# A change to a kernel

A Trainium2 kernel in raw Bass. Each change is traced through the code before it is run; then its result is given, and at the end why.

## The inputs

From the reference program:

~~~python
kernel_name = 'mk_flamingo_gated_d4_seqx_r8_5355d6'
~~~

The reference program's inputs, by name, type and shape:

~~~text
x: float32 [2, 256, 512]
ctx_4096: float32 [2, 512, 512]
g_xattn: float32 [4]
g_ffn: float32 [4]
L0_xattn_Wq: float32 [512, 4096]
L0_xattn_Wk: float32 [512, 512]
L0_xattn_Wv: float32 [512, 512]
L0_xattn_Wo: float32 [4096, 512]
L0_ffn_W_org: float32 [512, 512]
L0_ffn_lora_down: float32 [8, 512, 64]
L0_ffn_lora_up: float32 [8, 64, 512]
L0_ffn_lora_keys: float32 [8, 128]
L0_ffn_Wq: float32 [128, 512]
L1_xattn_Wq: float32 [1536, 512]
L1_xattn_Wk: float32 [384, 512]
L1_xattn_Wv: float32 [384, 512]
L1_xattn_Wo: float32 [512, 1536]
L1_ffn_route_w: float32 [8, 512]
L1_ffn_A: float32 [8, 16, 512]
L1_ffn_Bw: float32 [8, 512, 16]
L2_xattn_Wq: float32 [512, 512]
L2_xattn_Wk: float32 [512, 128]
L2_xattn_Wv: float32 [512, 128]
L2_xattn_Wo: float32 [512, 512]
L2_ffn_gate_w: float32 [1376, 512]
L2_ffn_up_w: float32 [1376, 512]
L2_ffn_down_w: float32 [512, 1376]
L2_ffn_gate_a: float32 [16, 512]
L2_ffn_gate_b: float32 [1376, 16]
L2_ffn_up_a: float32 [16, 512]
L2_ffn_up_b: float32 [1376, 16]
L2_ffn_down_a: float32 [16, 1376]
L2_ffn_down_b: float32 [512, 16]
L3_xattn_x1_scale: float32 [1]
L3_xattn_x1_zp: float32 [1]
L3_xattn_x2_scale: float32 [1]
L3_xattn_x2_zp: float32 [1]
L3_ffn_w_gate: float32 [1376, 512]
L3_ffn_w_up: float32 [1376, 512]
L3_ffn_w_down: float32 [512, 1376]
~~~

## The kernel

This version passes the check below. Parts that the changes do not touch are left out, as marked.

~~~python
from contextlib import ExitStack
import concourse.bass as bass
from concourse import mybir
ALU = mybir.AluOpType
ACT = mybir.ActivationFunctionType
AX = mybir.AxisListType
F32 = mybir.dt.float32
F32R = mybir.dt.float32r
BF16 = mybir.dt.bfloat16
U32 = mybir.dt.uint32
F8 = mybir.dt.float8e4
P = 128
D = 512
KT = D // P
B = 2
ROWS = 512
RT = ROWS // P
CTX = 512
S = CTX + ROWS // B
VT = S // P
HI, LO = 0, 1
PAIRS = ((HI, HI), (HI, LO), (LO, HI))
FH = 1376
FT = -(-FH // P)
FPAD = FT * P
# ... lines 26 to 32 left out
class Count:
    def __init__(self, sem):
        self.sem, self.n, self.it, self.per = sem, 0, None, 0
# ... lines 36 to 40 left out
    def at(self, n):
        return n if self.it is None else self.it * self.per + (self.base + n)
# ... lines 43 to 46 left out
    def wait(self, engine, n=None):
        engine.wait_ge(self.sem, self.at(self.n if n is None else n))
class Attention:
    def __init__(self, tag, heads, kv, hd, tiles, first_tile, before):
# ... lines 51 to 56 left out
        for h in range(heads):
            n = RT * h
            if h + 1 < heads:
                last[n + 1] = ("Q", h + 1, 0)
            last[n + 6], last[n + 7], last[n + 8], inner[n + 9] = [("O", h, r) for r in range(RT)]
        for u in range(1, kv):
            n = RT * self.g * u
            inner[n - 2], inner[n - 1], inner[n] = ("K", u, 0), ("K", u, 2), ("K", u, 1)
        for u in range(0, kv, 2):
            n, v, h = RT * self.g * u, [("V", u, c) for c in range(6)], self.g * u - 1
            if u == 0:
                last[0], inner[2], last[2], inner[3], last[3], inner[4] = v
            else:
                inner[n + 2], last[n + 2], inner[n + 3], inner[n + 4], last[n + 4], inner[n + 5] = v
                last[n + 3], inner[n + 6], last[n + 6], inner[n + 7] = [("O", h, r) for r in range(RT)]
                last[n + 7], inner[n + 8], last[n + 8], inner[n + 9] = [("O", h + 1, r) for r in range(RT)]
        self.tail = [("O", heads - 1, 2), ("O", heads - 1, 3)]
        for at in (inner, last):
            for n in [n for n, job in at.items() if job in self.tail]:
# ... lines 76 to 81 stand in the diff
        self.bank = {j: 7 for j in order}
        for c in range(3):
            self.bank["K", 0, c] = c
        for c in (0, 1, 3):
            self.bank["V", 0, c] = 6
        self.bank[self.tail[0]], self.bank[self.tail[1]] = 3, 6
        self.free, used = {}, {}
        for j in order[3:-2]:
            self.free[j] = used.get(self.bank[j], 0)
            used[self.bank[j]] = self.place[j]
        self.hi_place = {j: i + 1 for i, j in enumerate(j for j in order if j[0] != "O")}
        need = [(RT * h - 3, 0, ("q", h, 0)) for h in range(heads)] + [(RT * h + 6, 1, ("o", h, 0)) for h in range(heads)]
        need += [(RT * self.g * u - 3, 1, ("k", u, 0)) for u in range(kv)]
        need += [(RT * self.g * u + 2, p, ("v", u, p)) for u in range(0, kv, 2) for p in range(2)]
        self.stream = [e for *_, e in sorted(need)]
        a, b = self.stream.index(("k", 0, 0)), self.stream.index(("q", 0, 0))
        self.stream[a], self.stream[b] = self.stream[b], self.stream[a]
        self.split = {e: i + 1 for i, e in enumerate(self.stream)}
        self.amax_at, self.scale_at, self.step_at, self.load_before, self.round_after, self.store_before = (
            {} for _ in range(6))
        for i, h in enumerate(tiles):
            n = first_tile + i
            self.amax_at[RT * h + 1], self.scale_at[RT * h + 5], self.step_at[RT * h + 9] = n, n, n
            self.load_before["q", h + 2, 0], self.round_after["o", h + 2, 0], self.store_before["o", h + 4, 0] = n, n, n
# ... lines 106 to 111 left out
        self.before = before.after if before else dict.fromkeys(count, 0)
        self.after = {n: self.before[n] + count[n] for n in count}
A0 = Attention("l0", 32, 4, 128, (2, 5, 8, 11, 18, 21, 24, 27), 0, None)
A1 = Attention("l1", 16, 4, 96, (2, 5, 10), 8, A0)
def build(nc, t, out):
    with ExitStack() as ctx:
        sems = {}
        def sem(name):
            if name not in sems:
                sems[name] = ctx.enter_context(nc.semaphore(name))
            return sems[name]
        def sb(name, shape, dt=F32, scope=ctx):
            return scope.enter_context(nc.sbuf_tensor(name, shape, dt))
        ps = ctx.enter_context(nc.psum_tensor("ps", [P, 8, 512], F32))
        w3gu = nc.dram_tensor("w3gu", (2, FPAD, D), BF16, kind="Internal").ap()
        w3d = nc.dram_tensor("w3d", (D, FPAD), BF16, kind="Internal").ap()
        def bank(b, n=512, p=P):
# ... lines 129 to 145 left out
        ctxT = sb("ctxT", [P, 2, KT, B * CTX], F32R, early)
        with ExitStack() as grp:
            raw = sb("raw", [P, 2, 512], F32, grp)
# ... lines 149 to 157 left out
            with ExitStack() as g2:
                vv0 = sb("vv0", [P, 2, B * VT, 2 * A0.hd], F32R, g2)
                worg = sb("worg", [P, KT, D], F32, g2)
                fwq = sb("fwq", [P, KT, P], F32, g2)
                w3a = sb("w3a", [P, 3 * D], F32, g2)
                fkeys = sb("fkeys", [P, 8], F32, g2)
            with ExitStack() as g2:
                vv1 = sb("vv1", [P, 2, B * VT, 2 * A1.hd], F32R, g2)
                l2wkv = sb("l2wkv", [P, 2, KT, 2 * P], F32R, g2)
                l2wq = sb("l2wq", [P, 2, KT, D], F32R, g2)
            with ExitStack() as g2:
                sb("kept4", [P, 2, B * VT, 2 * A1.hd], F32, g2)
                sb("kept5", [P, KT, 2 * P], F32, g2)
                l2wkv_raw = sb("l2wkv_raw", [P, KT, 2 * P], F32, g2)
                sb("kept6", [P, KT, D], F32, g2)
                l2wq_raw = sb("l2wq_raw", [P, KT, D], F32, g2)
            spare = rows_and_turned[:].rearrange("p a c -> p (a c)")
            w3in, w3y = spare[:, 0:3 * D], spare[:, 3 * D:6 * D]
            w3amax, w3inv = spare[:, 6 * D:6 * D + 3 * NQ], spare[:, 6 * D + 3 * NQ:6 * D + 6 * NQ]
            w3scale = spare[:, 6 * D + 6 * NQ:6 * D + 6 * NQ + 3 * NQ // 2].bitcast(BF16)
            w3o = spare[:, 6 * D + 8 * NQ:6 * D + 8 * NQ + 3 * D // 2].bitcast(BF16)
            small = spare[:, 6 * D + 8 * NQ + 3 * D // 2:]
# ... lines 180 to 186 stand in the diff
            down = sb("down", [P, KT, D], F32, grp)
            up = sb("up", [P, KT, D], F32, grp)
            msum = sb("msum", [P, KT, B], F32, grp)
            qc = sb("qc", [P, B], F32, grp)
            soft = sb("soft", [B, 16], F32, grp)
            coef = sb("coef", [B, 8], F32, grp)
            coefT = sb("coefT", [8, B], F32, grp)
            member = sb("member", [8, D], F32, grp)
            spread = sb("spread", [P, KT, B], F32, grp)
            hT = sb("hT", [P, KT, ROWS], F32, grp)
        with ExitStack() as grp:
            sb("kept1", [P, 2, 512], F32, grp)
            wa = sb("wa", [P, KT, 136], F32, grp)
            wb = sb("wb", [P, D], F32, grp)
            top = sb("top", [P, RT, 1], F32, grp)
            hit = sb("hit", [P, RT, 8], F32, grp)
            order8 = sb("order8", [P, 8], F32, grp)
            best = sb("best", [P, RT, 1], F32, grp)
            wh = sb("wh", [P, RT, P], F32, grp)
            whT = sb("whT", [P, ROWS], F32, grp)
        with ExitStack() as grp:
# ... lines 208 to 212 left out
            prob2 = sb("prob2", [P, 3, 2, CTX], F32, grp)
            oT2 = sb("oT2", [P, 2, ROWS], F32, grp)
            sb("kept2", [P, 8, CTX], F32, grp)
            vaug = sb("vaug", [P, 8, L2KV, 32], F32, grp)
            rden2 = sb("rden2", [P, RT * 4], F32, grp)
            with ExitStack() as g2:
                k3T = sb("k3T", [P, L2KV, B, CTX], F32R, g2)
# ... lines 220 to 239 left out
        rowc = sb("rowc", [P, RT])
        with ExitStack() as grp:
            ctxn = sb("ctxn", [P, 2 * KT, D], F32, grp)
            fe = sb("fe", [P, D], F32, grp)
            fh = sb("fh", [P, D], F32, grp)
            f2gb3 = sb("f2gb3", [96, FT, 2, P], F32R, grp)
            f2a = sb("f2a", [P, 2, KT, 96], F32R, grp)
            f2aT = sb("f2aT", [96, ROWS], F32R, grp)
            f2db = sb("f2db", [16, D], F32, grp)
            f2daT = sb("f2daT", [16, ROWS], F32, grp)
            zeros = sb("zeros", [P, D], F32R, grp)
            f2h = sb("f2h", [P, 2, 2, D], F32R, grp)
        with ExitStack() as grp:
            q1T = sb("q1T", [P, KT, ROWS], BF16, grp)
            colc = sb("colc", [P, B, D], F32, grp)
            xqT = sb("xqT", [P, KT, ROWS], BF16, grp)
            me = sb("me", [P, FPAD], F32, grp)
            mh = sb("mh", [P, FPAD], F32, grp)
            h8 = sb("h8", [P, FPAD], F8, grp)
# ... lines 259 to 264 stand in the diff
            v.sem_inc(sem("layer_done"), 1)
        def add_to_x(r, b, gate, counter):
            nc.vector.scalar_tensor_tensor(x[:, r, :], bank(b), tg[:, gate:gate + 1], x[:, r, :],
                                           ALU.mult, ALU.add).then_inc(counter, 1)
        def ln_first_dve(v):
            v.wait_ge(sem("x_loaded"), 16)
            for r in range(RT):
                dve_seq.inc(nc.vector.bn_stats(stat[:, r, :], x[:, r, :]))
            dve_seq.wait(v)
            for r in range(RT):
                dve_seq.inc(nc.vector.bn_aggr(mv[:, r, :], stat[:, r, :]))
            dve_seq.wait(v)
            nc.vector.tensor_scalar(vare[:], mv[:, :, 1], 1e-5, None, ALU.add).then_inc(sem("ln_var"), 1)
            v.wait_ge(sem("ln_rstd"), 1)
            for r in range(RT):
                nc.vector.tensor_scalar(xn[:, r, :], x[:, r, :], mv[:, r, 0:1], rstd[:, r:r + 1],
                                        ALU.subtract, ALU.mult).then_inc(sem("rows_ready"), 1)
        def ln_row(s, r):
            return 1 + RT * (s - 1) + r + 1
# ... lines 284 to 302 left out
        def ln_first_pool(g):
            g.wait_ge(sem("ln_var"), 1)
            g.wait_ge(sem("const"), 4)
            nc.gpsimd.tensor_tensor(rstd[:], vare[:], neghalf[:], ALU.pow).then_inc(sem("ln_rstd"), 1)
# ... lines 307 to 311 left out
        TURN_BANK = {0: 4, 2: 4, 4: 4}
        def turn_row(pe, u, r):
            first = TURN_BANK.get(u, 0)
# ... lines 315 to 317 left out
            for k in range(KT):
                last = nc.tensor.transpose(ps[:, first + r, k * P:(k + 1) * P], xn[:, r, k * P:(k + 1) * P], ident[:])
# ... lines 320 to 330 left out
        def turn_act(a, u, plain=False, which=range(RT)):
            for r in which:
                a.wait_ge(sem("turned"), RT * u + r + 1)
                to = (xTf if plain else xT[:, HI])[:, :, r * P:(r + 1) * P]
                nc.scalar.activation(to, bank(TURN_BANK.get(u, 0) + r).rearrange("p (k c) -> p k c", k=KT),
                                     ACT.Copy).then_inc(sem("xT_hi"), 1)
        def turn_dve(v, u, which=range(RT)):
            for r in which:
                v.wait_ge(sem("xT_hi"), RT * u + r + 1)
                nc.vector.tensor_tensor(xT[:, LO, :, r * P:(r + 1) * P],
                                        bank(TURN_BANK.get(u, 0) + r).rearrange("p (k c) -> p k c", k=KT),
                                        xT[:, HI, :, r * P:(r + 1) * P].bitcast(F32),
                                        ALU.subtract).then_inc(sem("xT_lo"), 1)
# ... lines 344 to 348 left out
        def att_wait(engine, A, name, n):
            if A.before[name] + n > 0:
                engine.wait_ge(sem(f"att_{name}"), A.before[name] + n)
        def att_sp(sp, A, u, between=None):
            def load_weights(n):
                if n in (0, A0.stored):
# ... lines 355 to 361 left out
                down = w3d.rearrange("(k p) (f c) -> p f k c", p=P, c=P)
                sp.dma_start(gate_up[:, n],
                             w3o[:, 0:2 * D].rearrange("p (w n) -> p w n", w=2)).then_inc(sem("w3_stored"), 16)
                sp.dma_start(down[:, n],
                             w3o[:, 2 * D:3 * D].rearrange("p (k c) -> p k c", k=KT)).then_inc(sem("w3_stored"), 16)
            late = list(A.store_before.items())
            for j, entry in enumerate(A.stream):
                w, h, part = entry
                if entry in A.load_before:
                    load_weights(A.load_before[entry])
                if entry in A.store_before:
                    store_weights(A.store_before[entry])
                if A is A1 and entry == ("q", 5, 0):
                    att2_early_sp(sp, l2wkv_raw, "l2_wkv")
                if A is A1 and entry == ("o", 14, 0):
                    sp.wait_ge(sem("w3_done"), 4 * A1.stored)
                    att2_early_sp(sp, l2wq_raw, "l2_wq")
                if j >= 2:
                    att_wait(sp, A, "split", j - 1)
# ... lines 381 to 387 stand in the diff
                    sp.dma_start(to[:, 0:n], t[f"{A.tag}_wv"][h // 2][:, part * n:(part + 1) * n]).then_inc(arrived, 16)
                elif w == "q":
                    sp.dma_start(to[:, 0:KT * A.hd], t[f"{A.tag}_wq"][h]).then_inc(arrived, 16)
                else:
                    sp.dma_start(to[0:A.hd], t[f"{A.tag}_wo"][h]).then_inc(arrived, 16)
                if j == 2 and between:
                    between()
            for entry, n in late:
                if entry not in A.split:
                    store_weights(n)
        def att_pool(g, A, layer_norm):
            def round_weights(n):
                g.wait_ge(sem("w3_step"), n * 3 + 3)
                nc.gpsimd.tensor_tensor(w3turn[:], one[:], one[:], ALU.mult)
                nc.gpsimd.tensor_scalar(w3y[:], w3y[:], 6.0, -6.0, ALU.min, ALU.max).then_inc(sem("w3_done"), 1)
                g.wait_ge(sem("w3_done"), n * 4 + 1)
                nc.gpsimd.tensor_tensor(w3y[:], w3y[:], w3a[:], ALU.add).then_inc(sem("w3_done"), 1)
                g.wait_ge(sem("w3_done"), n * 4 + 2)
                if n:
                    g.wait_ge(sem("w3_stored"), n * 32)
                nc.gpsimd.tensor_tensor(w3o[:], w3y[:], w3a[:], ALU.subtract).then_inc(sem("w3_done"), 1)
                g.wait_ge(sem("w3_done"), n * 4 + 3)
                nc.gpsimd.tensor_tensor(blocks(w3o[:]), blocks(w3o[:]), per_block(w3scale[:]),
                                        ALU.mult).then_inc(sem("w3_done"), 1)
            for j, entry in enumerate(A.stream):
                w, h, part = entry
                n = KT * A.hd
                if w == "k":
                    dst, src = wk[:, :, 0:n], raw[:, j % 2, 0:n]
                    att_wait(g, A, "w_full", A.place["K", h - 1, 1] if h else 0)
                elif w == "v":
                    dst, src = wv[:, :, part * n:(part + 1) * n], raw[:, j % 2, 0:n]
                    att_wait(g, A, "w_full", A.place["V", h - 2, 5] if h else 0)
                elif w == "q":
                    dst, src = wq[:, h % 2, :, 0:n], raw[:, j % 2, 0:n]
                    att_wait(g, A, "w_full", A.place["Q", h - 2, 0] if h >= 2 else 0)
                else:
                    dst, src = wo[0:A.hd, h % 2], raw[0:A.hd, j % 2, :]
                    att_wait(g, A, "w_full", A.place["O", h - 2, RT - 1] if h >= 2 else 0)
                att_wait(g, A, f"raw{j % 2}", 16 * (j // 2 + 1))
                nc.gpsimd.tensor_tensor(dst[:, HI], src, one[0:src.shape[0], :].to_broadcast(src.shape),
                                        ALU.mult).then_inc(sem("att_split_hi"), 1)
                att_wait(g, A, "split_hi", j + 1)
                nc.gpsimd.tensor_tensor(dst[:, LO], src, dst[:, HI].bitcast(F32),
                                        ALU.subtract).then_inc(sem("att_split"), 1)
                if entry in A.round_after:
                    round_weights(A.round_after[entry])
                if A is A1 and entry == ("o", 6, 0):
# ... lines 436 to 442 stand in the diff
            return values_of[A][:, part, b * VT + 2 * j:b * VT + 2 * j + 2, :]
        def att_pe(pe, A, u):
            hd = A.hd
            vv = values_of[A]
            def wait(name, n):
                att_wait(pe, A, name, n)
            def job(what):
                kind, h, c = what
                b = A.bank[what]
# ... lines 452 to 457 stand in the diff
                                                    start=(k == 0 and (wp, xp) == PAIRS[0]),
                                                    stop=(k == KT - 1 and (wp, xp) == PAIRS[-1]))
                elif kind == "V":
                    wait("split", A.split["v", h, 1])
                    batch, j = divmod(c, 3)
                    for i in range(2):
                        for k in range(KT):
                            for xp, wp in PAIRS:
                                if j < 2:
                                    lo = batch * CTX + (2 * j + i) * P
                                    keys = ctxT[:, xp, k, lo:lo + P]
                                else:
                                    lo = batch * (ROWS // B) + i * P
                                    keys = xT[:, xp, k, lo:lo + P]
                                last = nc.tensor.matmul(ps[:, b, i * 2 * hd:(i + 1) * 2 * hd], keys,
                                                        wv[:, wp, k * 2 * hd:(k + 1) * 2 * hd],
                                                        start=(k == 0 and (xp, wp) == PAIRS[0]),
                                                        stop=(k == KT - 1 and (xp, wp) == PAIRS[-1]))
                elif kind == "Q":
                    wait("split", A.split["q", h, 0])
                    for k in range(KT):
                        for wp, xp in PAIRS:
                            last = nc.tensor.matmul(bank(b, 512, hd), wq[:, h % 2, wp, k * hd:(k + 1) * hd],
                                                    xT[:, xp, k, :], start=(k == 0 and (wp, xp) == PAIRS[0]),
                                                    stop=(k == KT - 1 and (wp, xp) == PAIRS[-1]))
                else:
                    wait("split", A.split["o", h, 0])
                    wait("oT", 2 * h + c // 2 + 1)
                    for op, wp in PAIRS:
                        last = nc.tensor.matmul(bank(b), oT[0:hd, h % 2, op, c * P:(c + 1) * P],
                                                wo[0:hd, h % 2, wp, :], start=(op, wp) == PAIRS[0],
                                                stop=(op, wp) == PAIRS[-1])
                last.then_inc(sem("att_w_full"), 1)
            def job_in_turn(what):
                wait("w", A.free[what])
                job(what)
            def scores(n):
                h, r = divmod(n, RT)
                b, group = r // 2, h // A.g
# ... lines 497 to 503 stand in the diff
                    wait("exps", n - 1)
                sc = ps[:, 2 * (n % 2):2 * (n % 2) + 2, :].rearrange("p a c -> p (a c)")
                for lo, hi in ((0, 512), (512, S)):
                    for qp, kp in PAIRS:
                        last = nc.tensor.matmul(sc[:, lo:hi], qT[0:hd, h % 2, qp, r * P:(r + 1) * P],
                                                kT[0:hd, kp, b, lo:hi], start=(qp, kp) == PAIRS[0],
                                                stop=(qp, kp) == PAIRS[-1])
                last.then_inc(sem("att_scores"), 1)
            def turn(m):
                wait("exps", m + 1)
                wait("pT", m)
                for j in range(VT):
                    last = nc.tensor.transpose(ps[:, 4 + j // 3, (j % 3) * P:(j % 3 + 1) * P],
                                               prob[:, m % 3, j * P:(j + 1) * P], ident[:])
                last.then_inc(sem("att_turned"), 1)
            def weighted(m):
                q, second = divmod(m, 2)
                b, group = q % B, q // (2 * A.g)
                if not second:
                    wait("pT", 2 * q + 2)
                    wait("oT", q)
                    if q == 0:
                        wait("w", A.place["V", 0, 3])
                    if q % (4 * A.g) < 2:
                        wait("w", A.place["V", group, 3 * b + 2])
                for j in range(3 * second, 3 * second + 3):
                    for vp, pp in PAIRS:
                        last = nc.tensor.matmul(bank(6, 256, hd),
                                                vv[:, vp, b * VT + j, group % 2 * hd:(group % 2 + 1) * hd],
                                                pT[:, q % 2, pp, j, :],
                                                start=(j == 0 and (vp, pp) == PAIRS[0]),
                                                stop=(j == VT - 1 and (vp, pp) == PAIRS[-1]))
# ... lines 536 to 553 stand in the diff
                if inner:
                    job_in_turn(inner)
                if 2 <= n < A.items + 2:
                    turn(n - 2)
                if n >= 4:
                    weighted(n - 4)
                if end:
                    job_in_turn(end)
            for what in A.tail:
                job(what)
        def projected(A, what, part):
            kind, h, c = what
            hd, b = A.hd, A.bank[what]
            if kind == "Q":
                return qT[0:hd, h % 2, part, :], bank(b, 512, hd)
            if kind == "V":
                return values_tile(A, part, h, c), bank(b, 4 * hd).rearrange("p (j d) -> p j d", j=2)
            if c < B:
                return kT[0:hd, part, c, 0:CTX], bank(b, 512, hd)
            return kT[0:hd, part, :, CTX:S], bank(b, 512, hd).rearrange("p (b q) -> p b q", b=B)
        def turned_p(m, part):
            return pT[:, (m // 2) % 2, part, :, (m % 2) * P:(m % 2 + 1) * P].rearrange("p (a j) c -> p a j c", a=2)
        def att_act(a, A, gate):
            hd = A.hd
            def wait(name, n):
                att_wait(a, A, name, n)
            def job(what):
                if what[0] == "O":
                    return
                wait("w_full", A.place[what])
                to, src = projected(A, what, HI)
                scale = {"K": 1.0, "Q": A.scale, "V": tg[:, gate:gate + 1]}[what[0]]
                nc.scalar.activation(to, src, ACT.Copy, scale=scale).then_inc(sem("att_w_hi"), 1)
            def turned(m):
# ... lines 588 to 590 left out
                nc.scalar.activation(turned_p(m, HI), ps[:, 4:6, 0:S // 2].rearrange(
# ... lines 592 to 599 left out
            for what in A.first:
                job(what)
            for n, inner, end in A.steps:
                early = inner and inner[0] != "O"
                if early:
                    if n < A.items:
                        exponentials(n)
                    job(inner)
# ... lines 608 to 611 left out
                if n >= 5 and n % 2 == 1:
# ... lines 613 to 615 left out
                    nc.scalar.activation(oT[0:hd, h % 2, HI, b * 256:(b + 1) * 256], bank(6, 256, hd),
                                         ACT.Copy).then_inc(sem("att_oT_hi"), 1)
                if end:
                    job(end)
        def att_dve(v, A, gate):
            hd = A.hd
            def wait(name, n):
                att_wait(v, A, name, n)
            def job(what):
                kind, h, c = what
                if kind == "O":
                    wait("w_full", A.place[what])
                    wait("w", A.place[what] - 1)
                    wait("rden", h + 1)
                    n = (RT * h + c) % 32
                    nc.vector.scalar_tensor_tensor(x[:, c, :], bank(A.bank[what]), rden[:, n:n + 1], x[:, c, :],
                                                   ALU.mult, ALU.add).then_inc(sem("att_w"), 1)
                    return
                wait("w_hi", A.hi_place[what])
                to, src = projected(A, what, LO)
                hi, _ = projected(A, what, HI)
                if kind == "K":
                    nc.vector.tensor_tensor(to, src, hi.bitcast(F32), ALU.subtract).then_inc(sem("att_w"), 1)
                else:
                    scale = A.scale if kind == "Q" else tg[:, gate:gate + 1]
                    nc.vector.scalar_tensor_tensor(to, src, scale, hi.bitcast(F32), ALU.mult,
                                                   ALU.subtract).then_inc(sem("att_w"), 1)
# ... lines 643 to 666 left out
            for what in A.first:
                job(what)
            for n, inner, end in A.steps:
# ... lines 670 to 674 left out
                if inner:
                    job(inner)
                if n % RT == 0 and RT <= n <= A.items:
                    wait("exps", n)
                    first = (n - RT) % 32
                    nc.vector.reciprocal(rden[:, first:first + RT],
                                         rsum[:, first:first + RT]).then_inc(sem("att_rden"), 1)
                if 2 <= n < A.items + 2:
                    m = n - 2
                    wait("pT_hi", m + 1)
                    nc.vector.tensor_tensor(turned_p(m, LO), ps[:, 4:6, 0:S // 2].rearrange(
                        "p a (j c) -> p a j c", j=3), turned_p(m, HI).bitcast(F32),
                        ALU.subtract).then_inc(sem("att_pT"), 1)
                if n >= 5 and n % 2 == 1:
# ... lines 689 to 691 left out
                    nc.vector.tensor_tensor(oT[0:hd, h % 2, LO, b * 256:(b + 1) * 256], bank(6, 256, hd),
                                            oT[0:hd, h % 2, HI, b * 256:(b + 1) * 256].bitcast(F32),
# ... lines 694 to 700 left out
                if end:
                    job(end)
            s = 1 if A is A0 else 3
            v.wait_ge(sem("w3_done"), 4 * A.stored)
            for r in range(RT):
                what = ("O", A.heads - 1, r)
                if what in A.tail:
                    job(what)
                ln_row_dve(v, s, r, sem("att_w"), A.before["w"] + A.place[what])
# ... lines 710 to 805 left out
        def mlp1_sp(sp):
            att_wait(sp, A1, "w_full", A1.place["K", A1.kv - 1, 1])
# ... lines 808 to 863 left out
        def att2_split_pool(g, w, given, name, n):
            g.wait_ge(sem(name), 16)
            nc.gpsimd.tensor_tensor(w[:, HI], given[:], one[:].unsqueeze(2).to_broadcast(given.shape),
                                    ALU.mult).then_inc(sem("l2_w_hi"), 1)
            g.wait_ge(sem("l2_w_hi"), n)
            nc.gpsimd.tensor_tensor(w[:, LO], given[:], w[:, HI].bitcast(F32), ALU.subtract).then_inc(sem("l2_w_lo"), 1)
# ... lines 870 to 893 left out
        def att2_kv_pe(pe, c):
# ... lines 895 to 898 left out
            for j in range(2):
                tile = 2 * c + j
                for k in range(KT):
                    for xp, wp in PAIRS:
                        last = nc.tensor.matmul(ps[:, KV_BANK[c], j * 256:(j + 1) * 256],
                                                ctxT[:, xp, k, tile * P:(tile + 1) * P], l2wkv[:, wp, k, :],
# ... lines 905 to 916 left out
        def att2_pe(pe):
            def query_row(r):
                pe.wait_ge(sem("xT_lo"), 2 * RT + r + 1)
# ... lines 920 to 925 left out
            def keys(i):
# ... lines 927 to 929 left out
                elif i >= 2:
# ... lines 931 to 940 left out
            def queries(g, p, before, n):
                pe.wait_ge(sem(before), n)
                turn_q(g, p).then_inc(sem("l2_q3_full"), 1)
            def shifted(g, p, before, n):
                pe.wait_ge(sem("l2_nmax"), g * N2 + (p + 1) * 2 * RT)
                pe.wait_ge(sem(before), n)
# ... lines 947 to 982 left out
            def rows(g, before, n):
                pe.wait_ge(sem("l2_o"), g + 1)
                pe.wait_ge(sem(before), n)
# ... lines 986 to 1061 left out
        def kv_part(c, lo):
            return bank(KV_BANK[c]).rearrange("p (t w n) -> p t w n", t=2, n=L2D)[:, :, lo * L2KV:(lo + 1) * L2KV, :]
# ... lines 1064 to 1173 left out
        def mx_fp6(v, out, src, q8, slot, parts):
# ... lines 1175 to 1186 left out
            for lo, hi, ready in parts:
                b = slice(lo // MXB, hi // MXB)
                step(nc.vector.scalar_tensor_tensor(blocks(q8[:, lo:hi]), blocks(src[:, lo:hi]), 2.0 ** (1 - SHIFT),
                                                    per_block(minv[:, b]), ALU.mult, ALU.mult, saturate=False))
                step(nc.vector.tensor_scalar(q8[:, lo:hi], q8[:, lo:hi], top, -top, ALU.min, ALU.max, saturate=False))
                nc.vector.tensor_tensor(blocks(out[:, lo:hi]), blocks(q8[:, lo:hi]), per_block(peak[:, b]),
                                        ALU.mult).then_inc(sem(ready), 1)
        W_COLS = {"wg": (0, 2 * D), "wd": (2 * D, 3 * D + 16)}
# ... lines 1195 to 1218 left out
        def f2_split_lo(g, part, n):
            lo, hi = W_COLS[part]
            g.wait_ge(sem(f"f2_{part}_hi"), n + 1)
            nc.gpsimd.tensor_tensor(f2w[:, n % 2, LO, lo:hi], f2raw[:, n % 3, lo:hi],
                                    f2w[:, n % 2, HI, lo:hi].bitcast(F32), ALU.subtract).then_inc(
# ... lines 1224 to 1255 left out
        def mlp2_pe(pe):
            pe.wait_ge(sem("f2_a_split"), 1)
            pe.wait_ge(sem("xT_lo"), 4 * RT)
# ... lines 1259 to 1306 left out
        def f2_split_hi(a, part, n):
            lo, hi = W_COLS[part]
# ... lines 1309 to 1314 left out
            nc.scalar.activation(f2w[:, n % 2, HI, lo:hi], f2raw[:, n % 3, lo:hi],
# ... lines 1316 to 1323 left out
        def mlp2_act(a):
            a.wait_ge(sem("f2_a"), 16)
            a.wait_ge(sem("layer_done"), 5)
            nc.scalar.activation(thrice(f2a[:, HI]), f2a_raw[:].unsqueeze(2).to_broadcast([P, KT, 3, 32]),
                                 ACT.Copy).then_inc(sem("f2_a_hi"), 1)
        def mlp2_loop_act(a):
# ... lines 1330 to 1335 left out
            for j in range(FT):
# ... lines 1337 to 1339 left out
                nc.scalar.activation(f2h[:, j % 2, HI], fh[:], ACT.Copy).then_inc(sem("f2_hi"), 1)
# ... lines 1341 to 1348 left out
        def mlp2_split_dve(v):
            v.wait_ge(sem("f2_a_hi"), 1)
            nc.vector.memset(zeros[:].bitcast(F32), 0.0)
            nc.vector.tensor_tensor(thrice(f2a[:, LO]), f2a_raw[:].unsqueeze(2).to_broadcast([P, KT, 3, 32]),
                                    thrice(f2a[:, HI]).bitcast(F32), ALU.subtract).then_inc(sem("f2_a_split"), 1)
# ... lines 1354 to 1376 left out
        def mlp2_dve(v):
# ... lines 1378 to 1380 left out
            for j in range(FT):
# ... lines 1382 to 1387 left out
                nc.vector.tensor_tensor(f2h[:, j % 2, LO], fh[:], f2h[:, j % 2, HI].bitcast(F32),
# ... lines 1389 to 1458 left out
        def mlp3_pe(pe):
# ... lines 1460 to 1465 left out
            def gate_up(r):
                pe.wait_ge(sem("m3_xT"), r + 1)
                for w in range(2):
# ... lines 1469 to 1472 left out
                    for lo in range(0, FPAD, 512):
                        hi = min(lo + 512, FPAD)
                        for k in range(KT):
                            last = nc.tensor.matmul(flat(3 * w)[:, lo:hi], xqT[:, k, r * P:(r + 1) * P],
                                                    wguT[:, w, k, lo:hi], start=(k == 0), stop=(k == KT - 1))
# ... lines 1478 to 1503 left out
        def mlp3_act(a):
# ... lines 1505 to 1518 left out
            for r in range(RT):
                for b, lo, hi in ((6, 0, 8), (7, 8, FT)):
                    a.wait_ge(sem("m3_hturned"), 2 * r + b - 5)
                    nc.scalar.activation(hqT[:, lo:hi, :].rearrange("p j c -> p (j c)"),
                                         ps[:, b, :].bitcast(BF16)[:, 0:(hi - lo) * P],
# ... lines 1524 to 1548 left out
            ln_row_out(v, 7, 0)
            quantise_row(0)
            att3_dve_row(v, 2)
            ln_row_out(v, 7, 1)
            att3_dve_row(v, 3)
            ln_row_out(v, 7, 2)
            ln_row_out(v, 7, 3)
            quantise_row(1)
            hidden(0)
            quantise_row(2)
            hidden(1)
            add(0)
            quantise_row(3)
            hidden(2)
            add(1)
            hidden(3)
            add(2)
            add(3)
# ... lines 1567 to 1572 stand in the diff
            sp.dma_start(gates[:], t["gates"].partition_broadcast(P)).then_inc(sem("gates_loaded"), 16)
            att_sp(sp, A0, 0, lambda: mlp0_early_sp(sp))
            mlp0_sp(sp)
            att_sp(sp, A1, 2)
            mlp1_sp(sp)
            att2_sp(sp)
            mlp2_early_sp(sp)
            mlp2_sp(sp)
            rows = out.rearrange("(r p) d -> p r d", p=P)
            for r in range(RT):
                sp.wait_ge(sem("m3_added"), r + 1)
                sp.dma_start(rows[:, r, :], x[:, r, :]).then_inc(sem("stored"), 16)
            sp.wait_ge(sem("stored"), RT * 16)
        @block.gpsimd
        def _(g):
            nc.gpsimd.memset(ident[:], 0.0).then_inc(sem("const"), 1)
            nc.gpsimd.memset(neghalf[:], -0.5).then_inc(sem("const"), 1)
            nc.gpsimd.memset(one[:], 1.0).then_inc(sem("const"), 1)
# ... lines 1591 to 1600 stand in the diff
            ln_pool(g, 3)
            att2_pool(g)
            ln_pool(g, 4)
            att2_keys_pool(g)
            mlp2_early_pool(g)
            ln_pool(g, 5)
            mlp2_pool(g)
            ln_pool(g, 6)
            ln_pool(g, 7)
        @block.tensor
        def _(pe):
            att_pe(pe, A0, 0)
            mlp0_pe(pe)
            att_pe(pe, A1, 2)
            mlp1_pe(pe)
            att2_pe(pe)
            att2_out_pe(pe)
            turn_pe(pe, 6)
            mlp2_pe(pe)
            att3_pe(pe)
# ... lines 1621 to 1633 stand in the diff
            mlp0_act(a)
            turn_act(a, 2)
            att_act(a, A1, 2)
            a.wait_ge(sem("w3_stored"), 32 * A1.stored)
            turn_act(a, 3, plain=True)
            att2_kv_act(a, 0)
            mlp1_act(a)
            att2_kv_act(a, 1)
            att2_kv_act(a, 2)
            turn_act(a, 4, which=range(2))
            att2_kv_act(a, 3)
            turn_act(a, 4, which=range(2, RT))
            att2_rows_act(a)
            mlp2_early_act(a)
            turn_act(a, 5, plain=True)
            mlp2_act(a)
            turn_act(a, 6)
            mlp2_loop_act(a)
            for r in range(RT):
                turn_b_act(a, r)
# ... lines 1654 to 1670 stand in the diff
            att_dve(v, A1, 2)
            mlp1_dve(v)
            for c in range(3):
                att2_kv_dve(v, c)
            turn_dve(v, 4, range(2))
            att2_kv_dve(v, 3)
            turn_dve(v, 4, range(2, RT))
            att2_dve(v)
            att2_out_dve(v)
            mlp2_split_dve(v)
            consts3_dve(v)
            turn_dve(v, 6)
            mlp2_dve(v)
            layer3_dve(v)
def layouts(i):
    import numpy as np
    def per_head(w, n):
        d = w.shape[1] // n
# ... lines 1689 to 1706 left out
    r = {
        "x": a["x"].reshape(ROWS, D),
        "ctxT": a["ctx_4096"].reshape(B * CTX, D).T,
        "gates": np.stack([a["g_xattn"], a["g_ffn"]], 1).reshape(8),
        "l0_wq": per_head(a["L0_xattn_Wq"], A0.heads),
        "l0_wk": per_head(a["L0_xattn_Wk"], A0.kv),
        "l0_wv": per_head(a["L0_xattn_Wv"], A0.kv // 2),
        "l0_wo": a["L0_xattn_Wo"].reshape(A0.heads, A0.hd, D),
# ... lines 1715 to 1729 left out
        "ctx": a["ctx_4096"].reshape(B * CTX, D),
# ... lines 1731 to 1750 left out
~~~

## The check

Each version is built for the chip and then run in the instruction-level simulator with its race detector on. The run must end, and the outputs must be finite and agree with the reference within bounds. A version can fail by a data race, a semaphore race, a deadlock, NaN or inf, wrong values, a read of memory that it has not written, or a refusal by the build. The simulator fills memory that was never written with NaN and refuses most reads of bytes that still belong to an earlier tile. The race detector takes semaphore waits and drains, with what follows from them, as order. Queue order serves between TensorE's matmuls and transposes, except in the row-tile case below; on another engine it does not order a compute instruction's write after an earlier compute instruction's read, whatever the distance. It also counts as data races, when nothing orders them, two engines on one PSUM bank and 32-partition quadrant, reads included; two matmuls from different row tiles of one tiling mode into one bank and quadrant; and two Pool instructions in which different Q7 cores both read or both write the same 16 partitions, the cores being counted from each operand's start partition. A wait on an engine's compute instruction covers its earlier compute instructions. Most reads of SBUF or PSUM bytes last written under another tensor's name are refused, padding included.

## Change 1, to the kernel above

~~~diff
--- before.py
+++ after.py
@@ -76,6 +76,8 @@
                 del at[n]
         self.steps = [(n, inner.get(n), last.get(n)) for n in range(self.items + 4)]
         self.first = [("K", 0, 0), ("K", 0, 1), ("K", 0, 2), ("Q", 0, 0)]
+        if before is None:
+            self.first = [("K", 0, 0), ("K", 0, 2), ("Q", 0, 0), ("K", 0, 1)]
         order = self.first + [j for _, *both in self.steps for j in both if j] + self.tail
         self.place = {j: i + 1 for i, j in enumerate(order)}
         assert len(self.place) == len(order) == 3 * kv + 3 * kv + heads + RT * heads
@@ -180,7 +182,7 @@
             nmax, rsum, rden, w3turn = small[:, 0:32], small[:, 32:64], small[:, 64:96], small[:, 96:97]
             values_of = {A0: vv0, A1: vv1}
         with ExitStack() as grp:
-            sb("kept0", [P, 12, 512], F32, grp)
+            sb("kept0", [P, 31, 512], F32, grp)
             ctxraw = sb("ctxraw", [P, KT, B * CTX], F32, grp)
         with ExitStack() as grp:
             sb("kept", [P, 12, 512], F32, grp)
@@ -259,6 +261,7 @@
             x8 = sb("x8", [P, D], F8, grp)
             hq = sb("hq", [P, 2, FPAD], BF16, grp)
             hqT = sb("hqT", [P, FT, P], BF16, grp)
+        CTX_PARTS = ((0, 0, 2), (0, 2, KT), (1, 0, KT))
         block = ctx.enter_context(nc.Block())
         def layer_done(v, counter, value):
             v.wait_ge(counter, value)
@@ -381,7 +384,9 @@
                 else:
                     att_wait(sp, A, "split", 0)
                 to, arrived = raw[:, j % 2, :], sem(f"att_raw{j % 2}")
-                if w == "k":
+                if A is A0 and j == 0:
+                    pass
+                elif w == "k":
                     sp.dma_start(to[:, 0:KT * A.hd], t[f"{A.tag}_wk"][h]).then_inc(arrived, 16)
                 elif w == "v":
                     n = KT * A.hd
@@ -436,7 +441,7 @@
                     att2_split_pool(g, l2wkv, l2wkv_raw, "l2_wkv", 1)
                 if A is A1 and entry == ("o", 13, 0):
                     att2_split_pool(g, l2wq, l2wq_raw, "l2_wq", 2)
-                if j == 2:
+                if j == (0 if A is A0 else 2):
                     layer_norm()
         def values_tile(A, part, pair, c):
             b, j = divmod(c, 3)
@@ -452,6 +457,8 @@
                 if kind == "K":
                     wait("split", A.split["k", h, 0])
                     for k in range(KT):
+                        if what == ("K", 0, 0) and A is A0 and k % 2 == 0:
+                            pe.wait_ge(sem("ctx_split"), k // 2 + 1)
                         for wp, xp in PAIRS:
                             rhs = ctxT[:, xp, k, c * CTX:(c + 1) * CTX] if c < B else xT[:, xp, k, :]
                             last = nc.tensor.matmul(bank(b, 512, hd), wk[:, wp, k * hd:(k + 1) * hd], rhs,
@@ -497,7 +504,7 @@
                 if r == 0:
                     wait("w", A.place["Q", h, 0])
                 if n % (RT * A.g) == 0:
-                    wait("w", A.place["K", group, 2])
+                    wait("w", max(A.place["K", group, 2], A.place["Q", h, 0]))
                 if n % (RT * A.g) == 2:
                     wait("w", A.place["K", group, 1])
                 if n >= 2:
@@ -536,18 +543,20 @@
                 if second:
                     last.then_inc(sem("att_pv"), 1)
             if A is A0:
-                pe.wait_ge(sem("ctx_split"), 1)
                 job(A.first[0])
                 turn_pe(pe, u)
-                pe.wait_ge(sem("ctx_split"), 2)
+                pe.wait_ge(sem("xT_lo"), RT)
                 job(A.first[1])
+                job(A.first[2])
+                pe.wait_ge(sem("ctx_split"), 3)
+                job(A.first[3])
             else:
                 job(A.first[0])
                 job(A.first[1])
                 turn_pe(pe, u)
-            pe.wait_ge(sem("xT_lo"), (u // 2 + 1) * RT)
-            job(A.first[2])
-            job(A.first[3])
+                pe.wait_ge(sem("xT_lo"), 2 * RT)
+                job(A.first[2])
+                job(A.first[3])
             for n, inner, end in A.steps:
                 if n < A.items:
                     scores(n)
@@ -1567,6 +1576,7 @@
         @block.sync
         def _(sp):
             context = t["ctxT"].rearrange("(k p) n -> p k n", p=P)
+            sp.dma_start(raw[:, 0, :], t["l0_wk"][0]).then_inc(sem("att_raw0"), 16)
             sp.dma_start(ctxraw[:, :, 0:CTX], context[:, :, 0:CTX]).then_inc(sem("ctx_loaded0"), 16)
             sp.dma_start(x[:], t["x"].rearrange("(r p) d -> p r d", p=P)).then_inc(sem("x_loaded"), 16)
             sp.dma_start(ctxraw[:, :, CTX:B * CTX], context[:, :, CTX:B * CTX]).then_inc(sem("ctx_loaded1"), 16)
@@ -1591,10 +1601,7 @@
             g.wait_ge(sem("const"), 3)
             nc.gpsimd.affine_select(out=ident[:], in_=ident[:], compare_op=ALU.not_equal, fill=1.0, base=0,
                                     pattern=[[-1, P]], channel_multiplier=1).then_inc(sem("const"), 1)
-            def before_output_weights():
-                ln_first_pool(g)
-                g.wait_ge(sem("ctx_split"), 2)
-            att_pool(g, A0, before_output_weights)
+            att_pool(g, A0, lambda: ln_first_pool(g))
             ln_pool(g, 1)
             mlp0_pool(g)
             att_pool(g, A1, lambda: ln_pool(g, 2))
@@ -1621,13 +1628,13 @@
             mlp3_pe(pe)
         @block.scalar
         def _(a):
-            for b in range(B):
+            for b, lo, hi in CTX_PARTS:
                 a.wait_ge(sem(f"ctx_loaded{b}"), 16)
-                nc.scalar.activation(ctxT[:, HI, :, b * CTX:(b + 1) * CTX], ctxraw[:, :, b * CTX:(b + 1) * CTX],
+                nc.scalar.activation(ctxT[:, HI, lo:hi, b * CTX:(b + 1) * CTX], ctxraw[:, lo:hi, b * CTX:(b + 1) * CTX],
                                      ACT.Copy).then_inc(sem("ctx_hi"), 1)
+            turn_act(a, 0)
             a.wait_ge(sem("gates_loaded"), 16)
             nc.scalar.activation(tg[:], gates[:], ACT.Tanh).then_inc(sem("gates_ready"), 1)
-            turn_act(a, 0)
             att_act(a, A0, 0)
             a.wait_ge(sem("w3_stored"), 32 * A0.stored)
             turn_act(a, 1, plain=True)
@@ -1654,17 +1661,19 @@
             mlp3_act(a)
         @block.vector
         def _(v):
-            def split_context(b):
+            def split_context(i):
+                b, lo, hi = CTX_PARTS[i]
                 cols = slice(b * CTX, (b + 1) * CTX)
-                v.wait_ge(sem("ctx_hi"), b + 1)
-                nc.vector.tensor_tensor(ctxT[:, LO, :, cols], ctxraw[:, :, cols], ctxT[:, HI, :, cols].bitcast(F32),
+                v.wait_ge(sem("ctx_hi"), i + 1)
+                nc.vector.tensor_tensor(ctxT[:, LO, lo:hi, cols], ctxraw[:, lo:hi, cols],
+                                        ctxT[:, HI, lo:hi, cols].bitcast(F32),
                                         ALU.subtract).then_inc(sem("ctx_split"), 1)
             split_context(0)
+            split_context(1)
             ln_first_dve(v)
-            split_context(1)
             turn_dve(v, 0)
+            split_context(2)
             v.wait_ge(sem("gates_ready"), 1)
-            v.wait_ge(sem("ctx_split"), 2)
             att_dve(v, A0, 0)
             mlp0_dve(v)
             turn_dve(v, 2)
~~~

### Trace

1. The hunks, in order.
 - `Attention`: for A0 only (`before is None`), `first` becomes K0, K2, Q0, K1. This alters `place`, `hi_place`, `free` and the count of `att_w`.
 - `kept0` grows from 12 to 31 rows of 512 floats, which moves `ctxraw`.
 - `CTX_PARTS` is new: three pieces of the context.
 - `att_sp`: entry 0 of A0 issues no DMA.
 - `att_pool`: `layer_norm()` runs at j = 0 for A0.
 - `att_pe` K job: waits on `ctx_split` at k = 0 and k = 2.
 - `scores`: the wait becomes a max over K2 and Q0.
 - `att_pe` prologue: new order and waits.
 - sync block: an early DMA to `raw[:, 0, :]`.
 - Pool block: a `ctx_split` wait is dropped.
 - ACT and DVE blocks: three context pieces; the Tanh comes after `turn_act`.

2. Places and banks for A0. `order` starts with K00, K02, Q00, K01, so `place` is K00 = 1, K02 = 2, Q00 = 3, K01 = 4. `self.bank["K", 0, c] = c` gives K00 bank 0, K01 bank 1, K02 bank 2; Q00 keeps bank 7. `hi_place` follows the same order, and both the ACT and DVE loops run `for what in A.first`, so `att_w` counts 1, 2, 3, 4 in that order.

3. `for j in order[3:-2]` formerly began with Q00 and now begins with K01. So `used[7]` no longer holds Q00's place, and `free["Q", 1, 0]` is 0 unless an earlier bank-7 job supplies one. Does a later job overwrite bank 7 before Q00 is evacuated? The first bank-7 job comes at n = 1 from `last[1]`, after `scores(0)`, which executes `wait("w", A.place["Q", h, 0])`, that is `att_w` ≥ 3. Q00's DVE read increments to 3 and follows its ACT read through `w_hi`. Closed by that wait.

4. The early weight DMA. `att_raw0` gets +16 from the sync block. The stream starts with ("k", 0, 0) after the swap, so the skipped entry is that weight, and A0.hd = 128 makes KT * hd = 512, the full row of `raw[:, 0, :]`. Pool waits `raw0` ≥ 16 at j = 0. The next raw0 DMA, at j = 2, waits `split` ≥ 1. The count and slot agree.

5. `ctx_split`. DVE increments it for (batch 0, k 0..1), (batch 0, k 2..3) and (batch 1, all k). K00 waits 1 at k = 0 and 2 at k = 2, which are the halves it reads. K01 reads batch 1 after `ctx_split` ≥ 3. ACT waits `ctx_loaded0`, `ctx_loaded0`, `ctx_loaded1` and increments `ctx_hi` three times; DVE waits i + 1. These match.

6. Could the prologue deadlock? DVE: split 0, split 1, layer norm, turn, split 2. Pool splits wk, then runs `ln_first_pool`, which needs `ln_var` from DVE; DVE's splits need only ACT and DMA. PE: K00 needs wk's split and two context pieces, then `turn_pe`, then `xT_lo` ≥ 4. `turn_act` stands after the three ACT copies, which need only loads. The Tanh moves after it, and `gates_ready` is awaited by DVE before `att_dve`; ACT's own use comes later on its queue. No cycle appears.

7. `turn_pe` for u = 0 uses banks 4 to 7 (`TURN_BANK` 0 → 4). K00 is in bank 0. Q00 into bank 7 follows `xT_lo` ≥ 4, so DVE's last read of bank 7 is complete. K02 reads `xT` after the same wait. Closed.

8. `ctxraw` starts 31 * 2048 = 63,488 bytes into its group, so the early-written weight tiles may no longer overlap it; this is the evident reason for dropping the Pool wait. The tiles declared after `raw` are in left-out lines, so the exact overlap cannot be formed here. DVE's last read of `ctxraw` is before `ctx_split` = 3, and PE's `scores(0)` comes after that value, which orders `prob` and the tiles computed from it; wk, wq and kT cannot be placed exactly.

9. `scores(0)` now. It has h = 0, r = 0, b = 0. Its waits are `place["Q", 0, 0]` = 3 and `max(A.place["K", group, 2], A.place["Q", h, 0])` = max(2, 3) = 3. The K1 wait stands under `n % (RT * A.g) == 2`, so it does not apply at n = 0, and the `exps` wait starts at n = 2. The operands are sound: kT batch 0 comes from K00 and K02, qT from Q00, all covered by `att_w` ≥ 3.

10. Its output: `sc = ps[:, 2 * (n % 2):2 * (n % 2) + 2, :]` is banks 0 and 1 for n = 0. S = 512 + 256 = 768, so the slice (0, 512) fills bank 0 and (512, 768) writes columns 0 to 255 of bank 1. Bank 1 is K01's bank. Is K01 evacuated by then? PE issues `job(A.first[3])`, K01 into bank 1 with all 512 columns, directly before the loop, then `scores(0)`. K01's readers are ACT, after `w_full` ≥ 4, writing kT HI, and DVE, after `w_hi` ≥ 4, giving `att_w` = 4. `scores(0)` asks only for 3.

11. Could another edge close it? In the old order Q0 was place 4, so the r == 0 wait of 4 covered all three K evacuations, bank 1 included. Now K01 is last, and 3 is already satisfied by Q00, whose evacuation comes before K01's on DVE. `ctx_split` ≥ 3 precedes K01 itself and says nothing of its readers. Between `job(A.first[3])` and the scores matmuls there is no other wait; the printed lines of `scores` run without a gap. So PE's write with `start=True` to bank 1 is unordered with ACT's and DVE's reads of bank 1, on the same 128 partitions.

12. On timing: after K01's last matmul PE goes straight on to `scores(0)`, while ACT must wake and read 512 columns and DVE must follow. The overlap is real rather than formal. The Trainium skill's PSUM page says that a TensorE write beside a ScalarE or VectorE read of one bank and quadrant is a collision, unarbitrated, that needs a semaphore. `scores(1)` uses banks 2 and 3, where K02 is covered by 3, and `scores(2)` waits K1, too late for bank 1.

13. Weighing. The early DMA, context pieces, bank 7 and prologue order close. The overlap of `ctxraw` with its neighbours stays unformed. The certain fault is bank 1: `scores(0)` writes it with `att_w` at 3 while K01's evacuation needs 4. Kept K values for batch 1 could also be corrupted, but the unordered accesses come first. The forecast is a data race on PSUM bank 1.

Verdict before the run: it fails with a data race (chance of passing: 4 in 100).

### Result

The version failed with a data race.

~~~text
PsumBankConflict: PSUM bank conflict (core 0): Activation READ(ps) and the earlier PE WRITE(ps) both use PSUM bank 1, partitions 0-31, and nothing orders them: the earlier instruction is PE instruction #70 and engine Activation is only synchronized with PE instructions through #64.
Prior Instruction I-1298 :  PE Matmult out=[dt.float32@ps_set+512:[[4096, 128], [1, 256]]] in=[dt.float32r@kT_set+512:[[3072, 128], [1, 256]], dt.float32r@qT_set+512:[[2048, 128], [1, 128]]] start_tensor_calc=False stop_tensor_calc=True tile_size=(128, 128) tile_position=(0, 0)  update:S[att_scores]++1
Current Instruction I-11411 : ACT Activation wait:S[att_w_full]>=4 out=[dt.float32r@kT_set+768:[[3072, 128], [1, 512]]] in=[dt.float32@ps_set+512:[[4096, 128], [1, 512]], 0, 1, 0] func=ActivationFunctionType.Copy  update:S[att_w_hi]++1
~~~

## Trying a fix

Steps 10 and 11 found it. PE #70, at `ps_set+512`, is the 256-column half of `scores(0)` in bank 1; I-11411, waiting `att_w_full` >= 4, is ACT's K01 evacuation. For A0, bank 5 separates them, and `scores(2)` already waits for K01 before `turn(0)` reuses it.

~~~diff
--- before.py
+++ after.py
@@ -85,4 +85,6 @@
         for c in range(3):
             self.bank["K", 0, c] = c
+        if before is None:
+            self.bank["K", 0, 1] = 5
         for c in (0, 1, 3):
             self.bank["V", 0, c] = 6
~~~

`scores(0)` no longer shares a bank with K01, whose evacuation may run beside it. Bank 5's earlier readers, from `turn_pe`, are done at `xT_lo` >= `RT`; its next writer, `turn(0)`, follows `scores(2)` and `att_w` >= 4. PE, ACT and DVE take the bank from the same table, and no place, count or space total changes. The remaining risk is the moved `ctxraw` beside weight tiles in left-out lines, which an earlier stop could have hidden. Chance of passing: 85 in 100.

The patched version passed the check.

The pass confirms that moving K01 to bank 5 cures the fault without a new wait; the patched version was not run on a chip. "256-column half" is wrong: those columns are 256 of the 768 of `scores(0)`, a third. K01 stays last, and no part of the change is given up. A wait for K01's place in `scores(0)` would also serve, at the cost of the overlap with its evacuation.

## Why change 1 failed

Two engines on one PSUM bank and quadrant need an order, whichever operands they use. The rule comes from the check's race detector; the Trainium skill's PSUM page agrees. Before the change Q(0, 0) had place 4, so the `r == 0` wait of `scores(0)` covered every K evacuation. A chip could be harmed (not run): that page reports collisions returning wrong data, and scores can replace K values before ACT or DVE reads them.

The trace in hindsight. The forecast was right, for the true cause. Steps 9 to 11 decided it. Step 1's phrase that the diff alters "the count of `att_w`" is false: `first` has four entries either way, so only the job that each value marks changes. Step 12's timing was a guess; the message shows missing order, not duration. Step 8 left the overlap of `ctxraw` open because of left-out lines; the patched version keeps that layout and passes, which settles it for the simulator. The second effect in step 13, corrupted K values, is gone in the patched version, because scores no longer share K(0, 1)'s bank.

To carry over. When jobs that share one completion counter are reordered, recompute which PSUM evacuations each existing wait value still covers, and compare that with the banks the next matmuls write, not only with the operands they read.
